# A change to a kernel

A Trainium2 kernel in raw Bass. Each change is traced through the code before it is run; then its result is given, and at the end why.

## The inputs

The reference program's inputs, by name, type and shape:

~~~text
x: float32 [4, 256, 128]
ctx_1024: float32 [4, 256, 128]
mask_BxSxS2_bk1: bool [4, 256, 256]
L0_attn_w_kv_down: float32 [128, 128]
L0_attn_w_kv_up: float32 [128, 2048]
L0_attn_w_q: float32 [128, 1024]
L0_attn_w_out: float32 [1024, 128]
L0_xattn_Wq_c: float32 [128, 128]
L0_xattn_bq_c: float32 [128]
L0_xattn_Wk_s: float32 [128, 128]
L0_xattn_bk_s: float32 [128]
L0_xattn_Wv_s: float32 [128, 128]
L0_xattn_bv_s: float32 [128]
L0_xattn_Wq_s: float32 [128, 128]
L0_xattn_bq_s: float32 [128]
L0_xattn_Wk_c: float32 [128, 128]
L0_xattn_bk_c: float32 [128]
L0_xattn_Wv_c: float32 [128, 128]
L0_xattn_bv_c: float32 [128]
L0_xattn_Wg: float32 [128, 256]
L0_xattn_bg: float32 [128]
L0_ffn_wqkv: float32 [2, 128, 1536]
L0_ffn_q_scale: float32 [2, 64]
L0_ffn_k_scale: float32 [2, 64]
L0_ffn_wo: float32 [2, 512, 128]
L0_ffn_ln_g: float32 [2, 128]
L0_ffn_ln_b: float32 [2, 128]
L0_ffn_w1: float32 [2, 128, 682]
L0_ffn_b1: float32 [2, 682]
L0_ffn_w2: float32 [2, 341, 128]
L0_ffn_b2: float32 [2, 128]
L1_attn_ln_g: float32 [128]
L1_attn_ln_b: float32 [128]
L1_attn_W_in: float32 [512, 128]
L1_attn_conv_w: float32 [256, 4]
L1_attn_conv_b: float32 [256]
L1_attn_W_x: float32 [40, 256]
L1_attn_W_dt: float32 [256, 8]
L1_attn_dt_bias: float32 [256]
L1_attn_A_log: float32 [256, 16]
L1_attn_D: float32 [256]
L1_attn_W_out: float32 [128, 256]
L1_xattn_W_q: float32 [128, 128]
L1_xattn_b_q: float32 [128]
L1_xattn_W_k: float32 [128, 128]
L1_xattn_b_k: float32 [128]
L1_xattn_W_v: float32 [128, 128]
L1_xattn_b_v: float32 [128]
L1_xattn_W_out: float32 [128, 128]
L1_xattn_b_out: float32 [128]
L1_ffn_w1: float32 [512, 128]
L1_ffn_conv_w: float32 [512, 1, 3]
L1_ffn_conv_b: float32 [512]
L1_ffn_w2: float32 [128, 512]
L2_attn_in_proj_weight: float32 [384, 128]
L2_attn_in_proj_bias: float32 [384]
L2_attn_rel_pos_keys: float32 [33, 128]
L2_attn_out_w: float32 [128, 128]
L2_attn_out_b: float32 [128]
L2_xattn_wq: float32 [128, 128]
L2_xattn_bq: float32 [128]
L2_xattn_wk: float32 [128, 128]
L2_xattn_bk: float32 [128]
L2_xattn_wo: float32 [128, 128]
L2_xattn_bo: float32 [128]
L2_ffn_gate_w: float32 [8, 128]
L2_ffn_w_gate: float32 [8, 128, 176]
L2_ffn_w_up: float32 [8, 128, 176]
L2_ffn_w_down: float32 [8, 176, 128]
L2_ffn_sw_gate: float32 [128, 176]
L2_ffn_sw_up: float32 [128, 176]
L2_ffn_sw_down: float32 [176, 128]
L2_ffn_shared_gate_w: float32 [1, 128]
L3_attn_Wq: float32 [128, 128]
L3_attn_Wk: float32 [128, 128]
L3_attn_Wv: float32 [128, 128]
L3_attn_Wo: float32 [128, 128]
L3_attn_slopes: float32 [16]
L3_xattn_Wq: float32 [128, 1024]
L3_xattn_Wk: float32 [128, 1024]
L3_xattn_Wv: float32 [128, 1024]
L3_xattn_Wo: float32 [1024, 128]
L3_xattn_bo: float32 [128]
L3_ffn_shared_up: float32 [512, 128]
L3_ffn_shared_gate: float32 [512, 128]
L3_ffn_shared_down: float32 [128, 512]
L3_ffn_routed_up: float32 [7, 512, 128]
L3_ffn_routed_gate: float32 [7, 512, 128]
L3_ffn_routed_down: float32 [7, 128, 512]
L3_ffn_router_w: float32 [7, 128]
~~~

## The kernel

This version passes the check below. Parts that the changes do not touch are left out, as marked.

~~~python
import numpy as np
import concourse.bass as bass
from concourse import mybir
from contextlib import ExitStack
F32 = mybir.dt.float32
BF16 = mybir.dt.bfloat16
U8 = mybir.dt.uint8
ALU = mybir.AluOpType
ACT = mybir.ActivationFunctionType
AX = mybir.AxisListType
P = 128
B, S = 4, 256
# ... lines 13 to 18 left out
        self.sem, self.before, self.per = sem, before, per
# ... lines 20 to 29 left out
        before = self.total[name]
# ... lines 31 to 34 left out
        self.sem, self.totals, self.name = sem, totals, name
        self.before, self.k, self.it, self.loops, self.per = 0, 0, None, 0, 0
# ... lines 37 to 56 left out
    for _ in range(n):
        pe.matmul(c.PS[:, bank, :], c.IDB[:, :], c.blank[:, :], start=True, stop=True, skip_group_check=True)
def two(ap):
    return ap.rearrange("p (a b) -> p a b", a=2)
class Core:
    def __init__(self, ctx, nc, totals):
        self.nc = nc
        self.sig = Signals(ctx, nc)
        def sb(name, shape, dt=F32):
            return ctx.enter_context(nc.sbuf_tensor(name, shape, dt))
        self.sb = sb
        self.X = sb("X", [P, T, P])
        self.XT = sb("XT", [P, B * S])
        self.CT = sb("CT", [P, B * S])
        self.Z = sb("Z", [P, T, P])
        self.PS = ctx.enter_context(nc.psum_tensor("PS", [P, 8, 512], F32))
        self.bn = sb("bn", [P, T, 6])
        self.mv = sb("mv", [P, T, 2])
        self.ln = sb("ln", [P, T])
        self.rs = sb("rs", [P, T])
        self.rt = sb("rt", [P, T])
        self.IDB = sb("IDB", [P, P], BF16)
        self.blank = sb("blank", [P, 512], BF16)
        self.arena = sb("arena", [P, 17408])
        self.small = sb("small", [P, 256])
        sems = {n: ctx.enter_context(nc.semaphore(n)) for n in ("dve_step", "act_step")}
        self.dve = Steps(sems["dve_step"], totals, "dve")
        self.act = Steps(sems["act_step"], totals, "act")
        self.x_ready = self.sig("x_ready", 2, 1)
        self.x_tile = None
        self.arena_free = None
    def take(self, start, *shape):
        n = int(np.prod(shape))
        ap = self.arena[:, start:start + n]
        assert start + n <= 17408
        if len(shape) == 2:
            ap = ap.rearrange("p (a b) -> p a b", a=shape[0])
        if len(shape) == 3:
            ap = ap.rearrange("p (a b c) -> p a b c", a=shape[0], b=shape[1])
        return ap
def refine(link, v, r, a, eps, tmp):
    link(v.scalar_tensor_tensor(tmp, a, eps, r, ALU.add, ALU.mult))
    link(v.scalar_tensor_tensor(tmp, tmp, -0.5, r, ALU.mult, ALU.mult))
    link(v.scalar_tensor_tensor(r, tmp, 1.5, r, ALU.add, ALU.mult))
class LayerEnd:
    def __init__(self, c, z_ready, last=False, early=False, counted=0, reload=False, spare=3, turned=True):
        self.spare, self.turned = spare, turned and not last
        self.c, self.z_ready, self.last, self.reload = c, z_ready, last, reload
        self.groups = [(0, T - 2), (T - 2, T)] if early else [(0, T)]
        self.counted, self.lead = counted, None
        if counted:
            self.bn_ready = c.sig("bn_ready", counted, 1)
        self.var_ready = c.sig("var_ready", len(self.groups), 1)
        self.rs_ready = c.sig("rs_ready", len(self.groups), 1)
        self.x_tile = c.sig("x_tile", T, 1)
        c.x_tile = self.x_tile
        if self.turned:
            self.xt_ps = c.sig("xt_ps", 2, 1)
            self.x_next = c.sig("x_ready", 2, 1)
        c.x_ready = self.x_next if self.turned else None
    def count(self, v, first, n):
        for t in range(n):
            z = self.c.Z[:, bass.ds(first + t, 1), :].rearrange("p a f -> p (a f)")
            ins = v.bn_stats(self.c.bn[:, bass.ds(first + t, 1), :].rearrange("p a f -> p (a f)"), z)
        ins.then_inc(self.bn_ready.sem, 1)
    def stats(self, v, g):
        c, (a, b) = self.c, self.groups[g]
        if self.counted:
            v.wait_ge(self.bn_ready.sem, self.bn_ready.at(0, self.counted))
        else:
            for n in range(a, b):
                ins = v.bn_stats(c.bn[:, n, :], c.Z[:, n, :])
            c.dve.link(v, ins)
        for n in range(a, b):
            ins = v.bn_aggr(c.mv[:, n, :], c.bn[:, n, :])
        ins.then_inc(self.var_ready.sem, 1)
    def tiles(self, v, g):
        c, (a, b) = self.c, self.groups[g]
        v.wait_ge(self.rs_ready.sem, self.rs_ready.at(0, g + 1))
        refine(lambda ins: c.dve.link(v, ins), v, c.rs[:, a:b], c.mv[:, a:b, 1], EPS, c.rt[:, a:b])
# ... lines 137 to 142 stand in the diff
            a.preload_act_table_set(LOGS)
        a.wait_ge(self.var_ready.sem, self.var_ready.at(0, g + 1))
        c.act.link(a, a.activation(c.ln[:, i:j], c.mv[:, i:j, 1], ACT.Ln, bias=c.eps, scale=1.0))
        a.activation(c.rs[:, i:j], c.ln[:, i:j], ACT.Exp, scale=-0.5).then_inc(self.rs_ready.sem, 1)
    def transposes(self, pe, g):
        c = self.c
        for n in range(*self.groups[g]) if self.turned else ():
            pe.wait_ge(self.x_tile.sem, self.x_tile.at(0, n + 1))
            ins = pe.transpose(c.PS[:, n // 4, (n % 4) * P:(n % 4) * P + P], c.X[:, n, :], c.ident)
            if n % 4 == 3:
                ins.then_inc(self.xt_ps.sem, 1)
    def early_stats(self, v):
        v.wait_ge(self.z_ready.sem, self.z_ready.at(B - 2, 1))
# ... lines 156 to 164 stand in the diff
            v.tensor_copy(c.XT[:, 0:512], c.PS[:, 0, :]).then_inc(self.x_next.sem, 1)
    def scalar(self, a):
        c, g = self.c, len(self.groups) - 1
        if g == 1 and self.turned:
            a.wait_ge(self.xt_ps.sem, self.xt_ps.at(0, 1))
            a.activation(c.XT[:, 0:512], c.PS[:, 0, :], ACT.Copy).then_inc(self.x_next.sem, 1)
        self.root(a, g)
        if self.lead:
            self.lead.lead_scalar(a)
        if self.turned:
            a.wait_ge(self.xt_ps.sem, self.xt_ps.at(0, 2))
            a.activation(c.XT[:, 512:1024], c.PS[:, 1, :], ACT.Copy).then_inc(self.x_next.sem, 1)
    def tensor(self, pe):
        if self.turned:
            if self.lead:
                self.lead.lead_tensor(pe)
            else:
                keep_warm(self.c, pe, self.spare, 5 if len(self.groups) == 2 else 14)
            self.transposes(pe, len(self.groups) - 1)
            keep_warm(self.c, pe, 3, 4)
        elif not self.last:
            keep_warm(self.c, pe, self.spare, 34)
    def gpsimd(self, g):
        pass
class Attention:
    H, D = 16, 64
    def __init__(self, c, wq, wk, wv, wo, wlat=None, causal=None, mask=None, bo=None):
        self.c, self.wq, self.wk, self.wv, self.wo, self.wlat = c, wq, wk, wv, wo, wlat
        self.causal, self.mask, self.bo = causal, mask, bo
        self.scale = 64.0 ** -0.5
        self.x_ready = c.x_ready
        s = c.sig
        self.N = n = 8 * B
        if wlat is not None:
            self.lat_done, self.lat_ev = s("lat_done", 2, 1), s("lat_ev", 2, 1)
        self.causal_ready = s("causal_ready", 1, 1) if causal is not None else None
        self.mask_ready = s("mask_ready", B, 1) if mask is not None else None
        self.xb_ready = s("xb_ready", 1, 1) if bo is not None else None
        self.kq_done, self.kq_ev = s("kq_done", n, 1), s("kq_ev", n, 1)
        self.v_done, self.v_ev = s("v_done", 4 * B, 1), s("v_ev", 4 * B, 1)
        self.s_done, self.mx_done, self.e_done = s("s_done", n, 1), s("mx_done", n, 1), s("e_done", n, 1)
        self.r_done, self.pn_done = s("r_done", n, 1), s("pn_done", n, 1)
        self.t_done, self.pt_ev = s("t_done", n, 1), s("pt_ev", n, 1)
        self.o_done, self.o_ev = s("o_done", n, 1), s("o_ev", n, 1)
        self.y_done, self.y_ev = s("y_done", 2 * B, 1), s("y_ev", B, 1)
        self.z_ready = s("z_ready", 1)
        t = c.take
        self.KT, self.QT = t(0, 8, 256), t(2048, 8, 256)
        self.V = t(4096, 2, 1024)
        self.Pr = t(6144, 3, 2, 512)
        self.PT = t(9216, 2, 2, 512)
        self.OT = t(11264, 16, 256)
        self.LT = t(15360, 1024)
        self.masks = 2 if mask is not None else 1
        self.MB = t(16384, 512).bitcast(BF16).rearrange("p (b k) -> p b k", b=2)
        self.nm = c.small[:, 0:12].rearrange("p (i h t) -> p i h t", i=3, h=2)
        self.ss = c.small[:, 16:28].rearrange("p (i h t) -> p i h t", i=3, h=2)
        self.ri = c.small[:, 32:50].rearrange("p (i h t) -> p i h t", i=3, h=2)
        if causal is not None:
            self.spans, self.w = [(0, 0, 128), (128, 1, 256)], 384
            self.blocks = [(0, 0), (128, 128), (256, 256)]
        else:
            self.spans, self.w = [(0, 0, 256), (256, 1, 256)], 512
            self.blocks = [(0, 0), (256, 128), (128, 256), (384, 384)]
    def tensor(self, pe):
        c, PS = self.c, self.c.PS
        pe.wait_ge(self.x_ready.sem, self.x_ready.at(0, 2))
        src = c.CT if self.wlat is None else self.LT
        def latent(k, bank):
            pe.matmul(PS[:, bank, :], self.wlat, c.XT[:, k * 512:(k + 1) * 512], start=True, stop=True)\
                .then_inc(self.lat_done.sem, 1)
        def keys_queries(j, bank):
            b, p = divmod(j, 8)
            cols = slice(b * S, (b + 1) * S)
            pe.matmul(PS[:, bank, 0:256], self.wk[:, p * P:(p + 1) * P], src[:, cols], start=True, stop=True,
                      skip_group_check=True)
            pe.matmul(PS[:, bank, 256:512], self.wq[:, p * P:(p + 1) * P], c.XT[:, cols], start=True, stop=True,
                      skip_group_check=True).then_inc(self.kq_done.sem, 1)
        def values_of(j, bank):
            b, h, t = j // 4, j // 2 % 2, j % 2
# ... lines 245 to 347 left out
        c, PS = self.c, self.c.PS
# ... lines 349 to 386 left out
        c, PS = self.c, self.c.PS
# ... lines 388 to 449 left out
            if b < B and r >= 4 and (r < 6 or b + 1 < B):
                values_of(4 * b + r - 2, 7)
            if self.mask is not None and b + 1 < B and r == 5:
                mask(b + 1)
            if i == self.N - 1:
                self.end.tiles(v, 0)
        output(B - 1, 0, 7)
        output(B - 1, 1, 6)
        v.wait_ge(self.z_ready.sem, self.z_ready.at(B - 1, 1))
    def gpsimd(self, g):
        c = self.c
        if self.bo is not None:
            g.wait_ge(self.x_ready.sem, self.x_ready.at(0, 2))
            g.tensor_tensor(c.Z[:, :, :], c.X[:, :, :], self.bo.unsqueeze(1).to_broadcast([P, T, P]), ALU.add)\
                .then_inc(self.xb_ready.sem, 1)
        n = 2 if self.causal is None else 3
        for i in range(self.N):
            g.wait_ge(self.r_done.sem, self.r_done.at(0, i + 1))
            p = self.Pr[:, i % 3, :, 0:self.w].rearrange("p h (t k) -> p h t k", t=n)
            ri = self.ri[:, i % 3, :, 0:n].unsqueeze(3).to_broadcast([P, 2, n, self.w // n])
            g.tensor_tensor(p, p, ri, ALU.mult).then_inc(self.pn_done.sem, 1)
class NarrowAttention:
    H = 16
    def __init__(self, c, wq, wk, wv, wo, bq=None, bk=None, bv=None, bo=None, band=None, spare=None):
        self.c, self.wq, self.wk, self.wv, self.wo = c, wq, wk, wv, wo
        self.bq, self.bk, self.bv, self.bo = bq, bk, bv, bo
        self.mask, self.band = band, None
        if band is not None:
            tables = spare[:, 0:2048].rearrange("p (a r b) -> p a r b", a=2, r=4)
            self.keys_add, self.queries_add = tables[:, 0], tables[:, 1]
            self.band = spare[:, 2048:2192].bitcast(BF16)
            self.band_ready = c.sig("band_ready", 1, 1)
        self.own, self.unit, self.keep = c.W("own"), c.W("unit"), c.W("keep")
        self.scale = 8.0 ** -0.5
        self.n, self.step = (144, 112) if band is not None else (256, 0)
        self.src = c.CT if band is None else c.XT
        self.x_ready, self.x_tile = c.x_ready, c.x_tile
        self.arena_free = c.arena_free
        self.led, self.half = False, 2
        s = c.sig
        self.cleared = s("cleared", 3, 1)
        self.tables = s("tables", 8 if band is not None else 1, 1)
        self.xb_ready = s("xb_ready", 1, 1) if bo is not None else None
        self.kp_done, self.k_ev = s("kp_done", 3, 1), s("k_ev", 3, 1)
        self.qp_done, self.q_ev = s("qp_done", 3, 1), s("q_ev", 3, 1)
        self.vp_done, self.v_ev = s("vp_done", 2, 1), s("v_ev", 2, 1)
        self.kq_first = s("kq_first", 2, 1)
        self.kq_ready = s("kq_ready", 4 * B - 1, 1)
        self.s_done, self.mx_done = s("s_done", 8 * B, 1), s("mx_done", 16 * B, 1)
        self.m_done, self.qm_ready = s("m_done", 4 * B, 1), s("qm_ready", 4 * B, 1)
        self.st_done, self.e_done = s("st_done", 8 * B, 1), s("e_done", 16 * B, 1)
        self.o_done, self.o_ev = s("o_done", 4 * B, 1), s("o_ev", 4 * B, 1)
        self.u_done, self.n_ready = s("u_done", 2 * B, 1), s("n_ready", 2 * B, 1)
        self.w_done, self.w_ev = s("w_done", B, 1), s("w_ev", B, 1)
        self.y_done = s("y_done", 1)
        self.z_ready = s("z_ready", 1)
        t = c.take
        self.KP = t(0, 8, 256)
        self.QP = t(2048, 8, 256)
        self.M = t(4096, 4, 256)
        self.V = t(5120, 8, 512)
        self.PT = t(9216, 8, 2 * self.n)
        self.OT = t(9216 + 16 * self.n, 8, 256)
        at = 9216 + 16 * self.n + 2048
        self.ON, self.OW = t(at, 2, P), t(at + 256, 256)
        self.KT, self.QT = t(at + 512, 3 * 256), t(at + 1280, 3 * 256)
        self.KT0, self.QT0 = t(at, 256), self.OW
        self.ri = c.small[:, 180:212].rearrange("p (t h) -> p t h", t=2)
        self.qm, self.qb, self.kb = c.small[:, 240:241], c.small[:, 241:242], c.small[:, 242:243]
        self.bqs = c.small[:, 243:244]
    def staged(self, key, b, m=1):
        if b == 0:
            return self.KT0 if key else self.QT0
        return (self.KT if key else self.QT)[:, (b - 1) * S:(b - 1 + m) * S]
    def keys(self, pe, b, m, out):
        pe.matmul(out, self.wk, self.src[:, b * S:(b + m) * S], start=True, stop=True, skip_group_check=True)\
            .then_inc(self.kp_done.sem, 1)
    def queries(self, pe, b, m, out):
        pe.matmul(out, self.wq, self.c.XT[:, b * S:(b + m) * S], start=True, stop=True, skip_group_check=True)\
            .then_inc(self.qp_done.sem, 1)
# ... lines 530 to 545 stand in the diff
            self.first_query(a)
    def first_query(self, a):
        if self.bq is not None:
            a.wait_ge(self.tables.sem, self.tables.at(0, 1))
        self.queried(a, 1, 0, 1, self.c.PS[:, 5, 0:256])
    def queried(self, a, k, b, m, src):
        a.wait_ge(self.qp_done.sem, self.qp_done.at(0, k))
        out = self.staged(False, b, m)
        if self.bq is None:
            ins = a.activation(out, src, ACT.Copy, scale=self.scale)
        else:
            ins = a.activation(out, src, ACT.Identity, bias=self.bqs, scale=self.scale)
        ins.then_inc(self.q_ev.sem, 1)
    def lead_vector(self, v):
        c = self.c
        c.wait_weights(v, self)
        c.dve.link(v, v.tensor_scalar(self.qm, self.keep[:, 0:1], self.scale, None, ALU.mult))
        if self.bq is not None:
            v.tensor_scalar(self.bqs, self.bq, self.scale, None, ALU.mult)
            c.dve.link(v, v.tensor_scalar(self.qb, self.qm, self.bq, None, ALU.mult))
            c.dve.link(v, v.tensor_scalar(self.kb, self.own[:, 0:1], self.bk, None, ALU.mult))
            v.tensor_tensor(self.kb, self.kb, self.unit[:, 0:1], ALU.add).then_inc(self.tables.sem, 1)
    def tensor(self, pe):
        c, PS, n, step = self.c, self.c.PS, self.n, self.step
        if self.band is not None:
            pe.wait_ge(self.x_ready.sem, self.x_ready.at(0, 2))
            pe.wait_ge(self.band_ready.sem, self.band_ready.at(0, 1))
        def values_of(b, bank):
            for t in range(4):
                at = b * S + t * P
                ins = pe.matmul(PS[:, bank, t * P:(t + 1) * P], self.src[:, at:at + P], self.wv,
                                start=True, stop=True, skip_group_check=True)
            ins.then_inc(self.vp_done.sem, 1)
        def masks(*banks):
            for k in banks if self.band is not None else ():
                pe.matmul(PS[:, k, 0:2 * n], c.IDB[:, :], self.band, start=True, stop=False, skip_group_check=True)
        def score(q, bank, t):
            i, rows = q // 4, slice(32 * (q % 4), 32 * (q % 4) + 32)
            return pe.matmul(PS[:, bank, t * n:(t + 1) * n], self.QP[rows, i % 8, t * P:(t + 1) * P],
                             self.KP[rows, i % 8, t * step:t * step + n], start=self.band is None, stop=True,
                             skip_group_check=True)
        def by_key(q, t):
            i, rows = q // 4, slice(32 * (q % 4), 32 * (q % 4) + 32)
            return pe.matmul(PS[:, 3 + q % 3, t * n:(t + 1) * n], self.KP[rows, i % 8, t * P:(t + 1) * P],
                             self.QP[rows, i % 8, t * step:t * step + n], start=self.band is None, stop=True,
                             skip_group_check=True)
        def first_scores():
            masks(0, 1, 2, 3)
            pe.wait_ge(self.kq_first.sem, self.kq_first.at(0, 2))
            for t in range(2):
                for q in range(4):
                    ins = score(q, q, t)
                    if t == 1 and q % 2 == 1:
                        ins.then_inc(self.s_done.sem, 1)
        def block(k, j):
            if k is not None:
                if k:
                    pe.wait_ge(self.e_done.sem, self.e_done.at(0, 2 * k - 1))
                if k == 0:
                    pe.wait_ge(self.q_ev.sem, self.q_ev.at(0, 3))
                if k % 2 == 0:
                    pe.wait_ge(self.qm_ready.sem, self.qm_ready.at(0, k // 2 + 1))
                masks(3 + 2 * k % 3, 3 + (2 * k + 1) % 3)
            if j is not None:
                pe.wait_ge(self.mx_done.sem, self.mx_done.at(0, 2 * j - 1))
                masks(2 * j % 3, (2 * j + 1) % 3)
                pe.wait_ge(self.kq_ready.sem, self.kq_ready.at(0, j // 2))
            for t in range(2):
                if k is not None:
                    by_key(2 * k, t)
                    ins = by_key(2 * k + 1, t)
                    if t == 1:
                        ins.then_inc(self.st_done.sem, 1)
                if j is not None:
                    score(2 * j, 2 * j % 3, t)
                    ins = score(2 * j + 1, (2 * j + 1) % 3, t)
                    if t == 1:
                        ins.then_inc(self.s_done.sem, 1)
        def maxima(i):
            pe.wait_ge(self.mx_done.sem, self.mx_done.at(0, 4 * i + 4))
            if i == 0:
                pe.wait_ge(self.k_ev.sem, self.k_ev.at(0, 3))
            else:
                pe.wait_ge(self.qm_ready.sem, self.qm_ready.at(0, i))
            for t in range(2):
                ins = pe.transpose(PS[:, 7, t * P:(t + 1) * P], self.M[:, i % 4, t * P:(t + 1) * P], c.ident)
            ins.then_inc(self.m_done.sem, 1)
        def values(i):
            b, r = divmod(i, 4)
            pe.wait_ge(self.e_done.sem, self.e_done.at(0, 4 * i + 4))
            if i == 0:
                pe.wait_ge(self.v_ev.sem, self.v_ev.at(0, 2))
            else:
                pe.wait_ge(self.o_ev.sem, self.o_ev.at(0, i))
            if b:
                if r < 2:
                    pe.wait_ge(self.n_ready.sem, self.n_ready.at(0, 2 * b - 1 + r))
                if r == 2:
                    pe.wait_ge(self.w_ev.sem, self.w_ev.at(0, b))
                if r == 3:
                    pe.wait_ge(self.z_ready.sem, self.z_ready.at(b - 1, 1))
            for t in range(2):
                for g in range(4):
                    h = 4 * g + r
                    ins = pe.matmul(PS[32 * g:32 * g + 32, 6, t * step:t * step + n],
                                    self.V[:, 2 * b + t, 32 * h:32 * h + 32],
                                    self.PT[:, i % 2 * 4 + g, t * n:(t + 1) * n], start=(t == 0), stop=(t == 1),
                                    skip_group_check=True)
            ins.then_inc(self.o_done.sem, 1)
        def by_row(b, t, bank):
            pe.wait_ge(self.o_ev.sem, self.o_ev.at(0, 4 * b + 4))
            if bank == 6 and t == 1:
                pe.wait_ge(self.o_ev.sem, self.o_ev.at(0, 4 * b + 5))
            for r in range(4):
                ins = pe.transpose(PS[:, bank, r * P:(r + 1) * P], self.OT[:, b % 2 * 4 + r, t * P:(t + 1) * P],
                                   c.ident)
            ins.then_inc(self.u_done.sem, 1)
        def back(b, bank):
            pe.wait_ge(self.n_ready.sem, self.n_ready.at(0, 2 * b + 2))
            if bank == 6:
                pe.wait_ge(self.o_ev.sem, self.o_ev.at(0, 4 * b + 6))
            for t in range(2):
                ins = pe.transpose(PS[:, bank, t * P:(t + 1) * P], self.ON[:, t, :], c.ident)
            ins.then_inc(self.w_done.sem, 1)
        def output(b, bank):
            pe.wait_ge(self.w_ev.sem, self.w_ev.at(0, b + 1))
            if bank == 6:
                pe.wait_ge(self.o_ev.sem, self.o_ev.at(0, 4 * b + 7))
            for t in range(2):
                ins = pe.matmul(PS[:, bank, t * P:(t + 1) * P], self.OW[:, t * P:(t + 1) * P], self.wo,
                                start=True, stop=True, skip_group_check=True)
# ... lines 677 to 685 stand in the diff
        pe.wait_ge(self.k_ev.sem, self.k_ev.at(0, 1))
        self.queries(pe, 2, 2, PS[:, 4, :])
        block(None, 2)
        pe.wait_ge(self.k_ev.sem, self.k_ev.at(0, 2))
        pe.wait_ge(self.q_ev.sem, self.q_ev.at(0, 2))
        values_of(0, 6)
        maxima(0)
        block(0, 3)
        block(1, 4)
        pe.wait_ge(self.v_ev.sem, self.v_ev.at(0, 1))
        values_of(2, 6)
        maxima(1)
        block(None, 5)
        block(None, 6)
        maxima(2)
        for i in range(1, 4 * B):
            b, r = divmod(i, 4)
            block(2 * i, 2 * i + 5 if i + 2 < 4 * B else None)
            values(i - 1)
            block(2 * i + 1, 2 * i + 6 if i + 3 < 4 * B else None)
            if b and r < 2:
                by_row(b - 1, r, 6)
            if b and r == 2:
                back(b - 1, 6)
            if b and r == 3:
                output(b - 1, 6)
            if i + 2 < 4 * B:
                maxima(i + 2)
        values(4 * B - 1)
        by_row(B - 1, 0, 2)
        by_row(B - 1, 1, 3)
        back(B - 1, 4)
        output(B - 1, 5)
        self.end.transposes(pe, 0)
    def scalar(self, a):
        c, PS, n = self.c, self.c.PS, self.n
        def keys(k, b, m, src):
            a.wait_ge(self.kp_done.sem, self.kp_done.at(0, k))
            out = self.staged(True, b, m)
            if self.bk is None:
                ins = a.activation(out, src, ACT.Copy)
            else:
                ins = a.activation(out, src, ACT.Identity, bias=self.bk, scale=1.0)
            ins.then_inc(self.k_ev.sem, 1)
        def exps(q):
            a.wait_ge(self.st_done.sem, self.st_done.at(0, q // 2 + 1))
            a.activation(self.PT[:, q % 8, :], PS[:, 3 + q % 3, 0:2 * n], ACT.Exp).then_inc(self.e_done.sem, 1)
        def out(i):
            a.wait_ge(self.o_done.sem, self.o_done.at(0, i + 1))
            a.activation(self.OT[:, i % 8, :], PS[:, 6, 0:256], ACT.Copy).then_inc(self.o_ev.sem, 1)
        def back(b, bank):
            a.wait_ge(self.w_done.sem, self.w_done.at(0, b + 1))
            a.activation(self.OW, PS[:, bank, 0:256], ACT.Copy).then_inc(self.w_ev.sem, 1)
        if self.half == 2:
            self.first_query(a)
        a.wait_ge(self.kq_first.sem, self.kq_first.at(0, 1))
        keys(1, 0, 1, PS[:, 4, 0:256])
        a.wait_ge(self.qp_done.sem, self.qp_done.at(0, 2))
        keys(2, 1, 1, PS[:, 6, 0:256])
        self.queried(a, 2, 1, 1, PS[:, 6, 256:512])
        keys(3, 2, 2, PS[:, 7, :])
        self.queried(a, 3, 2, 2, PS[:, 4, :])
        for i in range(4 * B):
            b, r = divmod(i, 4)
            exps(4 * i)
            exps(4 * i + 1)
            if i:
                out(i - 1)
            exps(4 * i + 2)
            exps(4 * i + 3)
            if b and r == 2:
                back(b - 1, 6)
        out(4 * B - 1)
        self.end.root(a, 0)
        back(B - 1, 4)
    def vector(self, v):
        c, PS, n = self.c, self.c.PS, self.n
        if self.band is not None:
            v.tensor_copy(self.band, self.mask).then_inc(self.band_ready.sem, 1)
        if not self.led:
            self.lead_vector(v)
# ... lines 767 to 868 left out
    def gpsimd(self, g):
# ... lines 870 to 877 left out
        if self.arena_free is not None:
            g.wait_ge(self.arena_free[0].sem, self.arena_free[1])
# ... lines 880 to 886 left out
        def head(b, r):
            keys, queries = self.staged(True, b), self.staged(False, b)
            k = b % 2 * 4 + r
            g.tensor_scalar(self.KP[:, k, :], keys, self.own[:, r:r + 1], self.unit[:, r:r + 1], ALU.mult, ALU.add)
            g.tensor_scalar(self.QP[:, k, :], queries, self.keep[:, r:r + 1], None, ALU.mult)\
# ... lines 892 to 923 left out
        self.z_ready = self.add_done
# ... lines 925 to 940 left out
        c, PS = self.c, self.c.PS
# ... lines 942 to 979 left out
        c, PS = self.c, self.c.PS
# ... lines 981 to 993 left out
        c, PS = self.c, self.c.PS
# ... lines 995 to 1091 left out
        self.z_ready = s("z_ready", 1)
# ... lines 1093 to 1134 left out
        c, PS = self.c, self.c.PS
# ... lines 1136 to 1204 left out
        c, PS = self.c, self.c.PS
# ... lines 1206 to 1233 left out
        c, PS = self.c, self.c.PS
# ... lines 1235 to 1305 left out
        self.o_done, self.b_ready, self.d_ready = s("o_done", 2), s("b_ready", 1), s("d_ready", 1)
        self.bx_ready = s("bx_ready", 1)
        self.g_exp, self.z_ready = s("g_exp", 1), s("z_ready", 1)
# ... lines 1309 to 1326 left out
        c, PS = self.c, self.c.PS
# ... lines 1328 to 1339 left out
        c, PS = self.c, self.c.PS
# ... lines 1341 to 1348 left out
        c, PS = self.c, self.c.PS
# ... lines 1350 to 1355 left out
        c, PS = self.c, self.c.PS
# ... lines 1357 to 1424 left out
        c, PS = self.c, self.c.PS
# ... lines 1426 to 1468 left out
        c, PS = self.c, self.c.PS
# ... lines 1470 to 1543 left out
        self.z_ready = s("z_ready", 1, 1)
# ... lines 1545 to 1554 left out
        c, PS = self.c, self.c.PS
# ... lines 1556 to 1578 left out
        c, PS = self.c, self.c.PS
# ... lines 1580 to 1592 left out
        c, PS = self.c, self.c.PS
# ... lines 1594 to 1669 left out
        self.y_ready, self.o_done = s("y_ready", B, 1), s("o_done", B, 1)
        self.z_ready = s("z_ready", 1)
# ... lines 1672 to 1693 left out
        c, PS = self.c, self.c.PS
# ... lines 1695 to 1756 left out
        for bank in (2, 3, 7, 5):
# ... lines 1758 to 1788 left out
        c, PS = self.c, self.c.PS
# ... lines 1790 to 1882 left out
        c, PS = self.c, self.c.PS
# ... lines 1884 to 2006 left out
class LocalLayers:
# ... lines 2008 to 2030 left out
        self.o_done, self.o_ev = s("o_done", 4 * n, 1), s("o_ev", 4 * n, 1)
# ... lines 2032 to 2038 left out
        self.z_ready = s("z_ready", 1)
# ... lines 2040 to 2069 left out
        c, PS = self.c, self.c.PS
# ... lines 2071 to 2261 left out
    def scalar(self, a):
        c, PS = self.c, self.c.PS
# ... lines 2264 to 2277 left out
        def keys(n, t):
            a.wait_ge(self.tr_done.sem, self.tr_done.at(0, 4 * n + 2 * t + 2))
            a.activation(self.KT[:, :, t * P:(t + 1) * P], PS[:, 4, :].rearrange("p (k q) -> p k q", k=4), ACT.Copy)\
                .then_inc(self.k_ev.sem, 1)
# ... lines 2282 to 2322 left out
        for p, q, r, z in self.turns():
# ... lines 2324 to 2368 left out
            if p is not None:
                keys(p, 0)
            if q is not None:
                out(q, 2)
            if p is not None:
                keys(p, 1)
    def vector(self, v):
        c, PS = self.c, self.c.PS
# ... lines 2377 to 2410 left out
        def queries(n, t):
            v.wait_ge(self.tr_done.sem, self.tr_done.at(0, 4 * n + 2 * t + 1))
            v.tensor_copy(self.QT[:, :, t * P:(t + 1) * P], PS[:, 5, :].rearrange("p (k q) -> p k q", k=4))\
                .then_inc(self.q_ev.sem, 1)
# ... lines 2415 to 2434 left out
        def stats(n):
            v.wait_ge(self.h2_done.sem, self.h2_done.at(0, n + 1))
            for t in range(2):
                ins = v.bn_stats(self.st[:, 6 * t:6 * t + 6], PS[:, 3, t * P:(t + 1) * P])
            link(ins)
            for t in range(2):
                ins = v.bn_aggr(self.mv2[:, 2 * t:2 * t + 2], self.st[:, 6 * t:6 * t + 6])
            ins.then_inc(self.var_ready.sem, 1)
# ... lines 2443 to 2476 left out
        for p, q, r, z in self.turns():
# ... lines 2478 to 2513 left out
            if r is not None:
                stats(r)
# ... lines 2516 to 2530 left out
            if p is not None:
                queries(p, 0)
            if q is not None:
                reciprocals(q, 3)
            if p is not None:
                queries(p, 1)
# ... lines 2537 to 2702 left out
def build(nc, dram, tables, totals, names):
    with ExitStack() as ctx:
# ... lines 2705 to 2726 left out
        def wait_weights(eng, stage):
            if stage.region == "first" and isinstance(stage, Attention):
# ... lines 2729 to 2736 left out
        makers = {
# ... lines 2738 to 2745 left out
            "L3a": lambda: NarrowAttention(c, W("L3a_wq"), W("L3a_wk"), W("L3a_wv"), W("L3a_wo"),
# ... lines 2747 to 2751 left out
            "L1x": lambda: NarrowAttention(c, W("L1x_wq"), W("L1x_wk"), W("L1x_wv"), W("L1x_wo"), W("L1x_bq"),
                                           W("L1x_bk"), W("L1x_bv"), W("L1x_bo")),
            "L2x": lambda: NarrowAttention(c, W("L2x_wq"), W("L2x_wk"), W("L2x_wk"), W("L2x_wo"), W("L2x_bq"),
# ... lines 2755 to 2760 left out
        for i, n in enumerate(names):
# ... lines 2762 to 2765 left out
            s.end = LayerEnd(c, s.z_ready, last=i == len(names) - 1, early=isinstance(s, (Attention, NarrowAttention, LocalLayers, Mamba, BitLinear, TwoWay)),
                             counted=s.ITERS if isinstance(s, Experts) else 0,
                             reload=isinstance(s, (Mamba, BitLinear, Experts)), spare=2 if isinstance(s, Mamba) else 3,
                             turned=names[i + 1:i + 2] != ["L1a"])
            c.arena_free = (s.z_ready, s.z_ready.last)
            stages += [s, s.end]
        last_x = stages[-1].x_tile
        for end, s in zip(stages[1::2], stages[2::2]):
            if isinstance(s, TwoWay) or isinstance(s, NarrowAttention) and s.band is None:
                end.lead, s.led = s, True
                s.half = 3 - len(end.groups)
        mambas, ternary = ([s for s in stages if isinstance(s, kind)] for kind in (Mamba, BitLinear))
# ... lines 2778 to 2808 left out
        def _(pe):
# ... lines 2810 to 2815 left out
            for s in stages:
                if isinstance(s, LayerEnd) is False:
# ... lines 2818 to 2820 left out
        def _(v):
# ... lines 2822 to 2826 left out
            for s in stages:
                if not isinstance(s, LayerEnd):
# ... lines 2829 to 2831 left out
        def _(a):
# ... lines 2833 to 2835 left out
            for s in stages:
                if not isinstance(s, LayerEnd):
# ... lines 2838 to 2840 left out
        def _(g):
            for s in stages:
                if not isinstance(s, LayerEnd):
                    wait_weights(g, s)
                if isinstance(s, (Mamba, BitLinear)) and ternary:
# ... lines 2846 to 2874 left out
~~~

## The check

Each version is built for the chip and then run in the instruction-level simulator with its race detector on. The run must end, and the outputs must be finite and agree with the reference within bounds. A version can fail by a data race, a semaphore race, a deadlock, NaN or inf, wrong values, a read of memory that it has not written, or a refusal by the build. The simulator fills memory that was never written with NaN and refuses most reads of bytes that still belong to an earlier tile.

## Change 1, to the kernel above

~~~diff
--- before.py
+++ after.py
@@ -137,6 +137,8 @@
         for n in range(a, b):
             v.tensor_scalar(c.X[:, n, :], c.Z[:, n, :], c.mv[:, n, 0:1], c.rs[:, n:n + 1],
                             ALU.subtract, ALU.mult).then_inc(self.x_tile.sem, 1)
+        if g == 0 and len(self.groups) == 2 and isinstance(self.lead, NarrowAttention):
+            self.lead.lead_vector(v)
     def root(self, a, g):
         c, (i, j) = self.c, self.groups[g]
         if self.reload and g == 0:
@@ -156,9 +158,9 @@
         self.stats(v, 0)
     def vector(self, v):
         c, g = self.c, len(self.groups) - 1
-        if isinstance(self.lead, NarrowAttention):
+        self.stats(v, g)
+        if g == 0 and isinstance(self.lead, NarrowAttention):
             self.lead.lead_vector(v)
-        self.stats(v, g)
         self.tiles(v, g)
         if self.turned and g == 0:
             v.wait_ge(self.xt_ps.sem, self.xt_ps.at(0, 1))
@@ -530,16 +532,12 @@
     def lead_tensor(self, pe):
         PS = self.c.PS
         self.c.wait_weights(pe, self)
-        pe.wait_ge(self.arena_free[0].sem, self.arena_free[1])
         self.keys(pe, 0, 1, PS[:, 4, 0:256])
-        self.keys(pe, 1, 1, PS[:, 6, 0:256])
         if self.half == 1:
             self.first_queries(pe)
     def first_queries(self, pe):
-        PS = self.c.PS
         pe.wait_ge(self.x_ready.sem, self.x_ready.at(0, self.half))
-        self.queries(pe, 0, 1, PS[:, 5, 0:256])
-        self.queries(pe, 1, 1, PS[:, 6, 256:512])
+        self.queries(pe, 0, 1, self.c.PS[:, 5, 0:256])
     def lead_scalar(self, a):
         if self.half == 1:
             self.c.wait_weights(a, self)
@@ -677,9 +675,12 @@
             ins.then_inc(self.y_done.sem, 1)
         if not self.led:
             self.keys(pe, 0, 1, PS[:, 4, 0:256])
-            self.keys(pe, 1, 1, PS[:, 6, 0:256])
         if self.half == 2:
             self.first_queries(pe)
+        if self.arena_free is not None:
+            pe.wait_ge(self.arena_free[0].sem, self.arena_free[1])
+        self.keys(pe, 1, 1, PS[:, 6, 0:256])
+        self.queries(pe, 1, 1, PS[:, 6, 256:512])
         pe.wait_ge(self.x_ready.sem, self.x_ready.at(0, 2))
         first_scores()
         self.keys(pe, 2, 2, PS[:, 7, :])
~~~

### Trace

1. Hunks in order.
   - `tiles`: after group 0 of a two-group end, `lead_vector` runs on the vector queue. It writes `small[:, 240:244]` and increments `tables`.
   - `vector`: `stats` now comes first, and `lead_vector` stays there only for a one-group end.
   - `lead_tensor`: drops the `arena_free` wait and keys 1 (bank 6).
   - `first_queries`: keeps only query 0 (bank 5).
   - `NarrowAttention.tensor`: keys 1 leaves the unled branch. An `arena_free` wait, keys 1 (bank 6, columns 0:256) and queries 1 (bank 6, columns 256:512) are added before `first_scores`.

2. Do the counts still match? Keys issue for batch 0, then 1, then 2-3, so `kp_done` runs 1, 2, 3. Queries issue in the same batch order, so `qp_done` runs 1, 2, 3. Scalar waits `keys(1, 0, ...)`, `keys(2, 1, ...)`, `keys(3, 2, ...)` and `queried` with k = 1, 2, 3. Every number still names its batch. The build order of semaphores is untouched.

3. Can the new PE order block? PE waits `x_ready` at `half`, then `arena_free`, then `x_ready` at 2. For half 1, the first increment comes from scalar after `xt_ps` 1, which belongs to the earlier `end.transposes(pe, 0)`. The `arena_free` value is the previous stage's last `z_ready`, which needs no matmul of the new stage. Scalar's `first_query` needs `qp_done` 1, issued before keys 1, and, with `bq`, `tables` 1 from `lead_vector`. No cycle appears in these lines.

4. Does query 0's staging still respect the arena? `queried` writes `QT0 = OW`. With n = 256, `at` = 9216 + 4096 + 2048 = 15360, so the bytes are arena columns 15616:15872. `qp_done` 1 used to follow `arena_free`; with half 1 it no longer does. In `Attention` that range lies in `LT` (15360:16384). However, `scalar` calls `self.root(a, g)` with g = 1 before `lead_scalar`, and root waits `var_ready` at 2. That increment follows `stats(v, 1)`, and the printed Attention vector stream ends with `v.wait_ge(self.z_ready.sem, self.z_ready.at(B - 1, 1))`. The write is therefore still behind the last Z there. With half 2, `first_query` runs in the stage after the end, again behind root.

5. Is bank 4 free for keys 0? After a NarrowAttention, `back(B - 1, 4)` uses it and scalar reads it into `OW`; PE's `output(B - 1, 5)` waits `w_ev` at B = 4, so the read is done before PE proceeds. In Attention the printed vector tail reads output from banks 7 and 6, not 4. The remaining bank use of Attention and of other predecessors is left out.

6. Is bank 5 free for query 0? After Attention the printed tail again names 7 and 6, so the late outputs miss bank 5. Bank 6, which is one of them, is exactly what moved behind `arena_free`. A NarrowAttention predecessor would put its last y in bank 5, and `x_ready` 1 does not by itself follow the vector read of it. Whether a checked chain puts one NarrowAttention directly after another is in omitted lines; L1x and L2x carry names that suggest a preceding "a" stage, without proving it.

7. Keys 1 and queries 1 in bank 6: the added wait covers the old stage. Both are complete writes with `start=True` on disjoint columns, nothing accumulates across them, and scalar reads only after waiting `qp_done` 2. `values_of(0, 6)` still waits `k_ev` 2 and `q_ev` 2.

8. Does the earlier `lead_vector` clobber or stall? It writes `small` 240:244; Attention's views end at column 50. Its weights wait now precedes Attention's final two output reads on vector. It would hang only if those weights were loaded after that stage's z; the load conditions are left out. Within it, `qm` is linked before `qb`, and `kb` before its add, as the Trainium skill's Vector page requires for a same-engine read after write. `tables` is still incremented once: the `len(self.groups) == 2` and `g == 0` tests exclude each other.

9. `stats` before `lead_vector` for one group touches `bn` and `mv`, disjoint from `small`. For an unled stage, the `None` test guards the new wait.

10. No printed chain yields a certain fault. The riskiest access is query 0 in bank 5 and its arena copy; the copy is closed by root's `var_ready` wait, the bank by Attention's 7 and 6 tail. A pass is forecast, with a PSUM race after another predecessor as the main remaining risk.

Verdict before the run: it passes the check (chance of passing: 69 in 100).

### Result

The version passed the check. It also gave the right result on a Trainium2 chip.

## Why change 1 passed

A near version failed with a data race:

~~~text
PsumBankConflict: PSUM bank conflict (core 0): DVE READ(PS) and the earlier PE WRITE(PS) both use PSUM bank 6, partitions 0-31, and nothing orders them: the earlier instruction is PE instruction #2124 and engine DVE is only synchronized with PE instructions through #2120.
Prior Instruction I-3097 :  PE Matmult out=[dt.float32@PS_set+3328:[[4096, 128], [1, 256]]] in=[dt.float32@XT_set+256:[[1024, 128], [1, 256]], dt.float32@w_rest_set+2422:[[12927, 128], [1, 128]]] start_tensor_calc=True stop_tensor_calc=True tile_size=(128, 128) tile_position=(0, 0)  update:S[qp_done]++1
[cut]
~~~

From that version to this one:

~~~diff
--- before.py
+++ after.py
@@ -534,12 +534,9 @@
         self.c.wait_weights(pe, self)
         self.keys(pe, 0, 1, PS[:, 4, 0:256])
-        self.keys(pe, 1, 1, PS[:, 6, 0:256])
         if self.half == 1:
             self.first_queries(pe)
     def first_queries(self, pe):
-        PS = self.c.PS
         pe.wait_ge(self.x_ready.sem, self.x_ready.at(0, self.half))
-        self.queries(pe, 0, 1, PS[:, 5, 0:256])
-        self.queries(pe, 1, 1, PS[:, 6, 256:512])
+        self.queries(pe, 0, 1, self.c.PS[:, 5, 0:256])
     def lead_scalar(self, a):
         if self.half == 1:
@@ -679,7 +676,10 @@
         if not self.led:
             self.keys(pe, 0, 1, PS[:, 4, 0:256])
-            self.keys(pe, 1, 1, PS[:, 6, 0:256])
         if self.half == 2:
             self.first_queries(pe)
+        if self.arena_free is not None:
+            pe.wait_ge(self.arena_free[0].sem, self.arena_free[1])
+        self.keys(pe, 1, 1, PS[:, 6, 0:256])
+        self.queries(pe, 1, 1, PS[:, 6, 256:512])
         pe.wait_ge(self.x_ready.sem, self.x_ready.at(0, 2))
         first_scores()
~~~

The riskiest place is PSUM bank 6, which the old stage's vector reads share with the new stage's early matmuls. `Attention.vector` calls `self.end.tiles(v, 0)` before `output(B - 1, 0, 7)` and `output(B - 1, 1, 6)`. `x_ready` at 1 follows only the first four group-0 tiles and their transposes, so PE can reach it while the bank 6 read is pending.

In the near version `lead_tensor` had no `arena_free` wait, and `first_queries` wrote `PS[:, 6, 256:512]` behind `x_ready` at 1 only. The message's PE instruction starts at 3328 = 6·512 + 256, reads XT from column 256 and updates `qp_done`: query 1. DVE was synchronized with PE only through #2120, and this was #2124. The DVE read is likely the old stage's last read of bank 6. The message does not print it.

Here keys 1 and query 1 stand behind `pe.wait_ge(self.arena_free[0].sem, self.arena_free[1])`, the previous stage's last `z_ready`. Query 0 stays early, but in bank 5, outside that printed tail. The deciding rule is the message's: two engines' accesses to one bank must be ordered. The Trainium skill's PSUM page likewise asks for semaphore guards by bank × quadrant, reads included.

The producer of the last `z_ready` increment is left out. The simulator pass covers the race check; the chip run is a separate right result.

The trace in hindsight. Step 7, with step 6, decided it: bank 6 "is exactly what moved behind `arena_free`", which is the place the near version raced. Step 6 also saw that `x_ready` at 1 need not follow a vector read of the old stage, though it applied this only to bank 5. It did not spell out that `tiles(v, 0)` precedes the bank 6 read; step 8 used that order for the weights wait. 

Step 5's remaining bank uses, step 6's chain of stages and step 8's weight loading rested on left-out lines. The pass settles them for the chains that were run; a chain not checked stays open (not run).

To carry over. When matmuls of the next stage are hoisted into the end of the previous one, check for each PSUM bank written whether the wait in front follows the old stage's last read of that bank. A signal from an early group of tiles may come before it.
